# Paired row-tiled score matmuls over three PSUM banks, with the output projection batched per four steps into spare columns of the PV bank

A Trainium2 kernel in raw Bass, reviewed for correctness before it was run.

## The reference

~~~python
import numpy as np
import jax
import jax.numpy as jnp
def _softmax(x, axis=-1):
    return jax.nn.softmax(x, axis=axis)
def _gelu(x):
    return jax.nn.gelu(x, approximate=True)
def _silu(x):
    return jax.nn.silu(x)
def _sigmoid(x):
    return jax.nn.sigmoid(x)
def _layernorm(x, axis=-1, eps=1e-05):
    m = jnp.mean(x, axis=axis, keepdims=True)
    v = jnp.var(x, axis=axis, keepdims=True)
    return (x - m) / jnp.sqrt(v + eps)
def _scatter_add(tgt, idx, src, axis=0):
    return tgt.at[idx].add(src)
def _segment_sum(src, seg, n):
    return jax.ops.segment_sum(src, seg, n)
kernel_name = 'mk_xattn_ffn_d1_seqx_r8_7d4d0a'
def setup_inputs(seed: int=0):
    np.random.seed(seed)
    _w = jnp.asarray
    def _rec_inputs():
        import jax
        import jax.numpy as jnp
        _rk = jax.random.key(seed)
        x = -0.0002928 + 1 * jax.random.normal(jax.random.fold_in(_rk, 1), (32, 128, 128), jnp.float32)
        _lenS = 128 - jax.random.randint(jax.random.fold_in(_rk, 7), (32,), 0, max(1, 128 // 4) + 1, jnp.int32)
        _lenS2 = 128 - jax.random.randint(jax.random.fold_in(_rk, 8), (32,), 0, max(1, 128 // 4) + 1, jnp.int32)
        _ctx_1024P = jax.random.normal(jax.random.fold_in(_rk, 11), (32, 16, 128), jnp.float32)
        _ctx_1024c = jax.random.dirichlet(jax.random.fold_in(_rk, 511), 0.3 * jnp.ones((16,), jnp.float32), (32, 128))
        _ctx_1024t = jnp.einsum('bsk,bkd->bsd', _ctx_1024c, _ctx_1024P)
        _ctx_1024t = _ctx_1024t * jax.lax.rsqrt(jnp.mean(jnp.square(_ctx_1024t)) + 1e-12) * 0.953939
        ctx_1024 = -1.39393e-06 + 0.999914 * (_ctx_1024t + 0.3 * jax.random.normal(jax.random.fold_in(_rk, 611), (32, 128, 128), jnp.float32))
        return (x, ctx_1024)
    x, ctx_1024 = _rec_inputs()
    def _L0_xattn_setup():
        import jax, jax.numpy as jnp
        import numpy as np
        HEADS = 16
        DIM_HEAD = 64
        key = jax.random.key(seed)
        k1, k2, k3, k4 = jax.random.split(key, 4)
        b, sq, skv, dim = (2, 256, 256, 128)
        inner = HEADS * DIM_HEAD
        return {'x_q': jax.random.normal(k1, (b, sq, dim), dtype=jnp.float32), 'x_kv': jax.random.normal(k2, (b, skv, dim), dtype=jnp.float32), 'W_qkv': jax.random.normal(k3, (dim, 3 * inner), dtype=jnp.float32) * dim ** (-0.5), 'W_out': jax.random.normal(k4, (inner, dim), dtype=jnp.float32) * inner ** (-0.5), 'b_out': jnp.zeros((dim,), dtype=jnp.float32)}
    _L0_xattn_all = _L0_xattn_setup()
    _L0_xattn_in = {k: v for k, v in _L0_xattn_all.items() if k in ('W_qkv', 'W_out', 'b_out')}
    del _L0_xattn_all
    def _L0_ffn_setup():
        import jax, jax.numpy as jnp
        import numpy as np
        B, S, H = (1, 128, 128)
        E = 128
        NEXP = 16
        TOPK = 2
        ALPHA = 1.702
        LIMIT = 7.0
        def _moe_forward(x, Wg, bg, Wgu, bgu, Wd, bd):
            b, s, h = x.shape
            xt = x.reshape(-1, h)
            logits = xt @ Wg.T + bg
            top_vals, top_idx = jax.lax.top_k(logits, TOPK)
            rw = jax.nn.softmax(top_vals.astype(jnp.float32), axis=-1).astype(xt.dtype)
            onehot = jax.nn.one_hot(top_idx, NEXP, dtype=xt.dtype)
            cw = jnp.einsum('tk,tke->te', rw, onehot)
            gu = jnp.einsum('th,ehf->tef', xt, Wgu) + bgu[None]
            gate = gu[..., ::2]
            up = gu[..., 1::2]
            gate = jnp.minimum(gate, LIMIT)
            up = jnp.clip(up, -LIMIT, LIMIT)
            glu = gate * jax.nn.sigmoid(gate * ALPHA)
            gated = (up + 1.0) * glu
            out_e = jnp.einsum('tef,efh->teh', gated, Wd) + bd[None]
            out = jnp.einsum('teh,te->th', out_e, cw)
            return out.reshape(b, s, h)
        key = jax.random.key(seed)
        ks = jax.random.split(key, 8)
        hidden_states = jax.random.normal(ks[0], (B, S, H), dtype=jnp.float32)
        Wg = jax.random.normal(ks[1], (NEXP, H), dtype=jnp.float32) / np.sqrt(H)
        bg = jax.random.normal(ks[2], (NEXP,), dtype=jnp.float32) * 0.01
        Wgu = jax.random.normal(ks[3], (NEXP, H, 2 * E), dtype=jnp.float32) / np.sqrt(H)
        bgu = jax.random.normal(ks[4], (NEXP, 2 * E), dtype=jnp.float32) * 0.01
        Wd = jax.random.normal(ks[5], (NEXP, E, H), dtype=jnp.float32) / np.sqrt(E)
        bd = jax.random.normal(ks[6], (NEXP, H), dtype=jnp.float32) * 0.01
        return {'hidden_states': hidden_states, 'Wg': Wg, 'bg': bg, 'Wgu': Wgu, 'bgu': bgu, 'Wd': Wd, 'bd': bd}
    _L0_ffn_all = _L0_ffn_setup()
    _L0_ffn_in = {k: v for k, v in _L0_ffn_all.items() if k in ('Wg', 'bg', 'Wgu', 'bgu', 'Wd', 'bd')}
    del _L0_ffn_all
    return {'x': x, 'ctx_1024': ctx_1024, 'L0_xattn_W_qkv': _L0_xattn_in['W_qkv'], 'L0_xattn_W_out': _L0_xattn_in['W_out'], 'L0_xattn_b_out': _L0_xattn_in['b_out'], 'L0_ffn_Wg': _L0_ffn_in['Wg'], 'L0_ffn_bg': _L0_ffn_in['bg'], 'L0_ffn_Wgu': _L0_ffn_in['Wgu'], 'L0_ffn_bgu': _L0_ffn_in['bgu'], 'L0_ffn_Wd': _L0_ffn_in['Wd'], 'L0_ffn_bd': _L0_ffn_in['bd']}
def reference(x, ctx_1024, L0_xattn_W_qkv, L0_xattn_W_out, L0_xattn_b_out, L0_ffn_Wg, L0_ffn_bg, L0_ffn_Wgu, L0_ffn_bgu, L0_ffn_Wd, L0_ffn_bd):
    import jax
    import jax.numpy as jnp
    def _L0_xattn_ref(x_q, x_kv, W_qkv, W_out, b_out):
        import jax, jax.numpy as jnp
        import numpy as np
        HEADS = 16
        DIM_HEAD = 64
        b, sq, dim = x_q.shape
        skv = x_kv.shape[1]
        inner = HEADS * DIM_HEAD
        scale = DIM_HEAD ** (-0.5)
        qkv = jnp.concatenate([x_q, x_kv], axis=1) @ W_qkv
        q, k, v = jnp.split(qkv, 3, axis=-1)
        q = q[:, :sq].reshape(b, sq, HEADS, DIM_HEAD).transpose(0, 2, 1, 3)
        k = k[:, sq:].reshape(b, skv, HEADS, DIM_HEAD).transpose(0, 2, 1, 3)
        v = v[:, sq:].reshape(b, skv, HEADS, DIM_HEAD).transpose(0, 2, 1, 3)
        dots = jnp.einsum('bhqd,bhkd->bhqk', q, k) * scale
        attn = jax.nn.softmax(dots, axis=-1)
        out = jnp.einsum('bhqk,bhkd->bhqd', attn, v)
        out = out.transpose(0, 2, 1, 3).reshape(b, sq, inner)
        return out @ W_out + b_out
    def _L0_ffn_ref(hidden_states, Wg, bg, Wgu, bgu, Wd, bd):
        import jax, jax.numpy as jnp
        import numpy as np
        B, S, H = (1, 128, 128)
        E = 128
        NEXP = 16
        TOPK = 2
        ALPHA = 1.702
        LIMIT = 7.0
        def _moe_forward(x, Wg, bg, Wgu, bgu, Wd, bd):
            b, s, h = x.shape
            xt = x.reshape(-1, h)
            logits = xt @ Wg.T + bg
            top_vals, top_idx = jax.lax.top_k(logits, TOPK)
            rw = jax.nn.softmax(top_vals.astype(jnp.float32), axis=-1).astype(xt.dtype)
            onehot = jax.nn.one_hot(top_idx, NEXP, dtype=xt.dtype)
            cw = jnp.einsum('tk,tke->te', rw, onehot)
            gu = jnp.einsum('th,ehf->tef', xt, Wgu) + bgu[None]
            gate = gu[..., ::2]
            up = gu[..., 1::2]
            gate = jnp.minimum(gate, LIMIT)
            up = jnp.clip(up, -LIMIT, LIMIT)
            glu = gate * jax.nn.sigmoid(gate * ALPHA)
            gated = (up + 1.0) * glu
            out_e = jnp.einsum('tef,efh->teh', gated, Wd) + bd[None]
            out = jnp.einsum('teh,te->th', out_e, cw)
            return out.reshape(b, s, h)
        return _moe_forward(hidden_states, Wg, bg, Wgu, bgu, Wd, bd)
    x = x + _L0_xattn_ref(_layernorm(x, axis=-1), ctx_1024, L0_xattn_W_qkv, L0_xattn_W_out, L0_xattn_b_out)
    x = x + _L0_ffn_ref(_layernorm(x, axis=-1), L0_ffn_Wg, L0_ffn_bg, L0_ffn_Wgu, L0_ffn_bgu, L0_ffn_Wd, L0_ffn_bd)
    return x
_drawn_inputs = setup_inputs
def setup_inputs(seed=0):
    import zlib
    import numpy as np
    out = dict(_drawn_inputs(seed))
    spreads = {'L0_xattn_b_out': (0.0, 0.1)}
    factors = {'L0_ffn_bgu': 8.0, 'L0_ffn_bd': 8.0}
    for name, (base, spread) in spreads.items():
        noise = np.random.default_rng([zlib.crc32(name.encode()), seed]).standard_normal(out[name].shape)
        drawn = base * np.exp(spread * noise) if base else spread * noise
        out[name] = jnp.asarray(drawn.astype(out[name].dtype))
    for name, factor in factors.items():
        out[name] = (out[name] * factor).astype(out[name].dtype)
    return out
~~~

## The kernel before

This version passed the check below.

Parts that the change does not touch are left out, as marked.

~~~python
from contextlib import ExitStack
import concourse.bass as bass
from concourse import mybir
F32 = mybir.dt.float32
F16 = mybir.dt.float16
I32 = mybir.dt.int32
U32 = mybir.dt.uint32
ALU = mybir.AluOpType
ACT = mybir.ActivationFunctionType
AX = mybir.AxisListType
P = 128
HI, LO = 0, 1
TOP = 16.0
TINY = 1e-30
EPS = 1e-5
ALPHA = 1.702
LIMIT = 7.0
NOWHERE = 1 << 20
def xattn_moe_kernel(nc, x, ctx, W_qkv, W_out, b_out, Wg, bg, Wgu, bgu, Wd, bd, out):
    NB, S, D = x.shape
    INNER = W_out.shape[0]
    NE = Wg.shape[0]
    DH = 64
    NH = INNER // DH
    PAIRS = NB // 2
    QUADS = NH // 4
    STEPS = 2 * QUADS
    ALLQ = PAIRS * STEPS
    TOK = NB * S
    ROOM = TOK + P
    ROW = P + 2
    BLOCKS = 2 * TOK // P + NE
    BPAIRS = BLOCKS // 2
    NBUF = 12
    NZ = 6
    VW = DH + 2
    assert S == P and D == P and NE == 16 and STEPS == 8 and BLOCKS == 80
    places = nc.dram_tensor("places", [NE * ROOM + P, ROW], F32, kind="Internal").ap()
    results = nc.dram_tensor("results", [2 * TOK, D], F32, kind="Internal").ap()
    bias_gu_rows = nc.dram_tensor("bias_gu_rows", [2, 2, NE * P], F16, kind="Internal").ap()
    bias_d_rows = nc.dram_tensor("bias_d_rows", [2, NE * P], F16, kind="Internal").ap()
    es = ExitStack()
    with es:
        def sb(name, shape, dt=F32):
            return es.enter_context(nc.sbuf_tensor(name, shape, dt))
        def sem(name):
            return es.enter_context(nc.semaphore(name))
        banks = [es.enter_context(nc.psum_tensor(f"bank{i}", [P, 512], F32)) for i in range(8)]
        score_bank = banks[0:2]
        pt_bank, o_bank, qk_bank, misc_bank, ot_bank, out_bank = banks[2:8]
        first_bank = (qk_bank, pt_bank)
        first_v_bank = (misc_bank, o_bank)
        choice = misc_bank[:, 0:4]
        place_all = misc_bank[:, 64:96].rearrange("p (j e) -> p j e", j=2)
        x_sb = sb("x_sb", [P, NB, D])
        ctx_sb = sb("ctx_sb", [P, NB, D])
        stage = sb("stage", [P, 4096])
        w_qkv = sb("w_qkv", [P, 2, 3 * INNER], F16)
        w_out = sb("w_out", [P, 2, 8, D], F16)
        w_gu = sb("w_gu", [P, 2, NE, 256], F16)
        w_d = sb("w_d", [P, 2, NE, D], F16)
        bias_gu = sb("bias_gu", [2, NE, 256], F16)
# ... lines 63 to 96 left out
        shift = sb("shift", [P, 2])
        under = sb("under", [P, 2])
        zeros = sb("zeros", [P, 512])
        qkf = sb("qkf", [P, 2, 512])
        qk = sb("qk", [P, 2, 2, 2, 8, 256], F16)
        v = sb("v", [P, 2, 2, 2, NH, VW], F16)
        qmax = sb("qmax", [P, 2, 4])
        nbias = sb("nbias", [P, 2, 4])
        probs = sb("probs", [P, 2, 4, P])
        pT = sb("pT", [P, 2, 2, 512], F16)
        rsum = sb("rsum", [P, 4])
        o_nat = sb("o_nat", [P, 4, 256])
        oT = sb("oT", [P, 2, 2, 256], F16)
        stats2 = sb("stats2", [P, 2, 6])
        mv2 = sb("mv2", [P, 2, 2])
        var_eps2 = sb("var_eps2", [P, 2])
        rstd2 = sb("rstd2", [P, 2])
        y = sb("y", [P, 2, D])
        yT = sb("yT", [P, 256])
        logits = sb("logits", [P, 2, NE])
        best = sb("best", [P, 2, 8])
        best_at = sb("best_at", [P, 2, 8], U32)
        egap = sb("egap", [P, 2])
        onehot = sb("onehot", [P, 4, NE])
        chosen16 = sb("chosen16", [P, 2, NE], F16)
        picked = sb("picked", [P, 4, NE])
        slots = sb("slots", [P, 2, 4], U32)
        denom = sb("denom", [P, 2])
        payload = sb("payload", [P, 2, 2, 2, ROW])
        bT = sb("bT", [P, 2, 2, 2, P], F16)
        gate = sb("gate", [P, 2, 2, P])
        up = sb("up", [P, 2, 2, P])
        sig = sb("sig", [P, 2, 2, P])
        glu = sb("glu", [P, 2, P])
        hidden = sb("hidden", [P, 2, 2, P])
        hT = sb("hT", [P, 2, 2, 256], F16)
        z = sb("z", [P, NZ, 2, P])
        blocks_f = sb("blocks_f", [P, 6, NE])
        blocks_i = sb("blocks_i", [P, NE], I32)
        table_f = sb("table_f", [P, 4])
        GROUPS = (BLOCKS + 2 + 5) // 6
        experts_row = sb("experts_row", [1, 6 * GROUPS])
        packing = sb("packing", [1, GROUPS])
        expert_groups = sb("expert_groups", [1, GROUPS], I32)
        block_starts = sb("block_starts", [1, P // 2], I32)
        first_starts = sb("first_starts", [1, P // 2])
        ends = sb("ends", [1, NE], I32)
# ... lines 144 to 166 left out
        def wait_alone(eng, name, value):
            wait(eng, name, value)
            if not isinstance(value, int):
                eng.sem_inc(s["carrier"], 1)
        def live(p, r, lag):
            return not isinstance(p, int) or 0 <= p * STEPS + r - lag < ALLQ
        def pair_live(q):
            return not isinstance(q, int) or 0 <= q < PAIRS
        USES = {"YT": -2, "LG": -2, "V0": 1, "V1": 1, "RANK": -2, "PREP": 2, "V2": 1, "V3": 1}
        ORDER = list(USES)
        SPREADS = {(0, "LG"): (2, 1), (0, "RANK"): (3, 2), (PAIRS - 2, "PREP"): (5, 2)}
# ... lines 178 to 183 left out
        FIRST, LAST = 2, PAIRS - 2
        DIRECT = (1, 4)
        VIA = [t for t in range(8) if t not in DIRECT]
        def copied_before(q, t):
            return (q - 1) * len(VIA) + sum(k < t for k in VIA)
        def direct_before(q, t):
            return (q - 1) * len(DIRECT) + sum(k < t for k in DIRECT)
        def qk_item(par, t, half):
            which, blk = (t % 4) // 2, 4 * (t // 4) + 2 * (t % 2)
            return qk[:, par, which, half, blk:blk + 2, :]
# ... lines 194 to 196 left out
        STAGES = 5
# ... lines 198 to 226 left out
        def _(sp):
# ... lines 228 to 255 left out
            for half in range(2):
                sp.dma_start(bias_gu[half:half + 1].rearrange("o e (c f) -> o e c f", c=2),
                             bias_gu_rows[half:half + 1].rearrange("o c (e f) -> o e c f", e=NE)).then_inc(s["bias_in"], 16)
                sp.dma_start(bias_d[half:half + 1].rearrange("o e f -> o (e f)"), bias_d_rows[half:half + 1]).then_inc(s["bias_in"], 16)
            sp.wait_ge(s["blank_ok"], 2)
            sp.dma_start(places[NE * ROOM:NE * ROOM + P, :], blank[:, :]).then_inc(s["blank_in"], 16)
# ... lines 262 to 287 left out
        def _(act):
# ... lines 289 to 291 left out
            act.dma_start(bg_bc[:, :], bg.rearrange("(o d) -> o d", o=1).broadcast_to([P, NE])).then_inc(s["in_small"], 16)
            act.dma_start(wg_nat[:, :], Wg).then_inc(s["in_small"], 16)
            act.dma_start(bgu_sb[:, :], bgu.rearrange("e (k f) -> (e k) f", k=8)).then_inc(s["in_small"], 16)
            act.dma_start(bd_sb[:, :], bd.rearrange("e (k f) -> (e k) f", k=8)).then_inc(s["in_small"], 16)
# ... lines 296 to 307 left out
            for c in range(3):
                third = slice(c * INNER, (c + 1) * INNER)
                nc.scalar.activation(w_qkv[:, HI, third], stage[:, third], ACT.Copy, scale=scale_to[:, 0:1]).then_inc(s["w_hi"], 1)
                if c == 0:
                    act.wait_ge(s["prep_mm"], 1)
                    nc.scalar.activation(xT[:, 0, HI, :], misc_bank[:, :], ACT.Copy).then_inc(s["prep_hi"], 1)
                    scale_ctx(1)
            def copy_qk(q, par, t):
                wait(act, "qk_mm", q * 8 + t + 1)
                if t in DIRECT:
                    wait(act, "score_mm", q * 8 - 8)
                    nc.scalar.activation(qk_item(par, t, HI).rearrange("p i n -> p (i n)"), qk_bank[:, :],
                                         ACT.Copy).then_inc(s["act_high"], 1)
                else:
                    k = copied_before(q, t)
                    wait(act, "qk_split", k - 1)
                    nc.scalar.activation(qkf[:, k % 2, :], qk_bank[:, :], ACT.Copy).then_inc(s["qk_copied"], 1)
            def v_high(q, par, k, bank=misc_bank):
                wait(act, "v_mm", q * 4 + k + 1)
                wait(act, "pv_mm", q * 8 - 12 + 4 * (k // 2))
                nc.scalar.activation(v[:, par, HI, k // 2, 8 * (k % 2):8 * (k % 2) + 8, 0:DH],
                                     bank[:, :].rearrange("p (h d) -> p h d", h=8), ACT.Copy).then_inc(s["v_hi"], 1)
            for t in range(8):
                act.wait_ge(s["qk_mm"], t + 1)
                nc.scalar.activation(qk_item(0, t, HI).rearrange("p i n -> p (i n)"), first_bank[t % 2][:, :],
                                     ACT.Copy).then_inc(s["first_high"], 1)
                if t >= 4:
                    v_high(0, 0, t - 4, first_v_bank[t % 2])
                if t == 5:
                    act.wait_ge(s["prep_mm"], 2)
                    nc.scalar.activation(xT[:, 1, HI, :], ot_bank[:, :], ACT.Copy).then_inc(s["prep_hi"], 1)
            exp_scale, bias_scale = act.alloc_register("exp_scale"), act.alloc_register("bias_scale")
            act.wait_ge(s["factors"], 1)
# ... lines 341 to 351 left out
                                         scale=scale_to[:, 3:4]).then_inc(s["d_hi"], 1)
                k = gu_chunk(p, r)
                if k is not None:
                    act.wait_ge(s["scales2"], 2)
                    e4, half = slice(4 * (k % 4), 4 * (k % 4) + 4), k // 4
                    nc.scalar.activation(w_gu[:, HI, e4, half * P:(half + 1) * P], gu_stage[:, half, e4], ACT.Copy,
                                         scale=scale_to[:, 5:6]).then_inc(s["gu_hi"], 1)
            def steps(p, par):
                for r in range(STEPS):
                    n = p * STEPS + r
                    if live(p, r, 6):
                        wait(act, "ot_mm", n - 5)
                        wait(act, "out_mm", n - 7)
                        nc.scalar.activation(oT[:, r % 2, HI, :], ot_bank[:, 0:256], ACT.Copy).then_inc(s["ot_hi"], 1)
                    if live(p, r, 1):
                        b = (r + 1) % 2
                        wait(act, "qmax_ok", n)
                        nc.scalar.activation(nbias[:, b, :], qmax[:, b, :], ACT.Copy, scale=bias_scale).then_inc(s["nbias_ok"], 1)
                        wait(act, "nbias_ok", n)
                        wait(act, "pt_mm", n - 2)
                        for k in range(4):
                            last = nc.scalar.activation(probs[:, b, k, :], score_bank[b][:, k * P:(k + 1) * P],
                                                        ACT.Exp, bias=nbias[:, b, k:k + 1], scale=exp_scale)
                        last.then_inc(s["exp_ok"], 1)
                    if r == (4 if p == PAIRS + 1 else 5) and pair_live(p - 2):
                        wait(act, "best_ok", p * 2 - 2)
                        wait(act, "wgt2_ok", p - 2)
                        for j in range(2):
                            nc.scalar.activation(egap[:, j:j + 1], best[:, j, 0:1], ACT.Exp, bias=best[:, j, 1:2],
                                                 scale=-1.0).then_inc(s["egap_ok"], 1)
                    if live(p, r, 2):
                        wait(act, "pt_mm", n - 1)
                        wait(act, "pv_mm", n - 3)
                        nc.scalar.activation(pT[:, r % 2, HI, :], pt_bank[:, :], ACT.Copy).then_inc(s["pt_hi"], 1)
                    if pair_live(p + 1):
                        copy_qk(p + 1, 1 - par, r)
# ... lines 388 to 393 left out
                    if ORDER[r] == "PREP" and pair_live(p + 2):
                        wait(act, "prep_mm", p + 3)
                        nc.scalar.activation(xT[:, par, HI, :], misc_bank[:, :], ACT.Copy).then_inc(s["prep_hi"], 1)
                    if ORDER[r] == "YT" and pair_live(p - 2):
                        wait(act, "yT_mm", p - 1)
                        nc.scalar.activation(yT[:, :], misc_bank[:, 0:256], ACT.Copy).then_inc(s["misc_free"], 1)
                    if isinstance(p, int):
                        weights_high(p, r)
# ... lines 402 to 405 left out
            def expert_steps(q, u, i):
# ... lines 407 to 412 left out
                if block_live(q, 0):
                    wait(act, "t_mm", q + 1)
                    wait(act, "gu_mm", q - 1)
                    nc.scalar.activation(bT[:, u % 2].rearrange("p a b c -> p (a b c)"), t_bank[u % 2][:, 0:512],
                                         ACT.Copy).then_inc(s["t_ok"], 1)
                if block_live(q, 3):
                    wait(act, "ht_mm", q - 2)
                    wait(act, "d_mm", q - 4)
                    nc.scalar.activation(hT[:, (u + 1) % 2, HI, :], ht_bank[(u + 1) % 2][:, 0:256], ACT.Copy).then_inc(s["ht_hi"], 1)
                if block_live(q, 1):
                    wait(act, "gate_ok", q)
                    wait(act, "glu_ok", q - 2)
                    nc.scalar.activation(sig[:, (u + 1) % 2], gate[:, (u + 1) % 2], ACT.Sigmoid, scale=ALPHA).then_inc(s["sig_ok"], 1)
            over_blocks(act, expert_steps)
            for g in range(NB // 4):
# ... lines 428 to 431 left out
        def _(pool):
            nc.gpsimd.memset(ident[:, :], 0.0).then_inc(s["zeroed"], 1)
            nc.gpsimd.memset(ident16[:, :], 0.0).then_inc(s["zeroed"], 1)
            nc.gpsimd.memset(ones16[:, :], 1.0).then_inc(s["zeroed"], 1)
# ... lines 436 to 444 left out
            nc.gpsimd.memset(v[:, :, HI, :, :, DH:VW], 1.0).then_inc(s["ones_v"], 1)
            nc.gpsimd.memset(v[:, :, LO, :, :, DH:VW], 0.0).then_inc(s["ones_v"], 1)
            def inverse_root(ready, count, mean_var, ve, rs, done, adds):
                wait_alone(pool, ready, count)
# ... lines 449 to 471 left out
            def split_qk(q, par, t):
# ... lines 473 to 475 left out
                if t == 0:
                    wait(pool, "score_mm", q * 8 - 8)
                nc.gpsimd.tensor_tensor(qk_item(par, t, HI), each, zeros[:, :].rearrange("p (i n) -> p i n", i=2),
                                        ALU.add).then_inc(s["qk_high"], 1)
                wait(pool, "qk_high", k + 1)
                nc.gpsimd.tensor_tensor(qk_item(par, t, LO), each, qk_item(par, t, HI), ALU.subtract).then_inc(s["qk_split"], 1)
            inverse_root("stat_agg", 4, mv, var_eps, rstd, "rstd_ok", 2)
            pool.wait_ge(s["in_small"], 16 * 5)
# ... lines 484 to 551 left out
        def _(dve):
# ... lines 553 to 566 left out
            def row_maxima(bank, n):
# ... lines 568 to 570 left out
                dve.wait_ge(s["row_max_ok"], spreads[0])
                nc.vector.tensor_scalar(diag[0:n, 0:n], ident[0:n, 0:n], row_max[0:n, 0:1], None, ALU.mult).then_inc(s["diag_ok"], 1)
                dve.wait_ge(s["spread_mm"], spreads[0])
            def make_scales(a, b, name):
# ... lines 575 to 584 left out
            def prep_rows(q):
                wait(dve, "rstd_ok", q + 1)
                wait(dve, "prep_mm", q)
                for j in range(2):
                    nc.vector.tensor_scalar(xhat[:, 0, j, :], x_sb[:, q * 2 + j, :], mv[:, j, 0:1], rstd[:, j:j + 1],
                                            ALU.subtract, ALU.mult).then_inc(s["xhat_ok"], 1)
            def prep_low(q, par, bank=misc_bank):
                wait(dve, "prep_hi", q + 1)
                nc.vector.tensor_tensor(xT[:, par, LO, :], bank[:, :], xT[:, par, HI, :], ALU.subtract).then_inc(s["misc_free"], 1)
            def v_low(q, par, k, bank=misc_bank):
                wait(dve, "v_hi", q * 4 + k + 1)
                heads = slice(8 * (k % 2), 8 * (k % 2) + 8)
# ... lines 597 to 635 left out
            for t in range(4, 8):
                first_low(t)
                if t == 4:
                    link(nc.vector.tensor_tensor(fac[:, 4:5], fac[:, 1:2], scale_from[:, 0:1], ALU.mult))
                    link(nc.vector.tensor_scalar(fac[:, 0:1], fac[:, 4:5], DH ** -0.5, None, ALU.mult))
                    nc.vector.tensor_scalar(fac[:, 2:3], fac[:, 4:5], -DH ** -0.5, None, ALU.mult).then_inc(s["factors"], 1)
                v_low(0, 0, t - 4, first_v_bank[t % 2])
                if t == 5:
                    prep_low(1, 1, ot_bank)
            def largest_of(p, item):
                first, n = SPREADS[p, item]
                row_maxima(misc_bank, n)
                nc.vector.tensor_reduce(top[:, first:first + 1], misc_bank[:, P:P + n], AX.X, ALU.max).then_inc(s["misc_free"], 1)
                dve.wait_ge(s["misc_free"], misc_before(p, item) + 1)
            def with_bias(p, item):
                a = SPREADS[p, item][0]
                largest_of(p, item)
                make_scales(a, a + 1, "scales2")
                dve.wait_ge(s["scales2"], 1 if a == 3 else 2)
            def split(hi, lo, src, scale):
                link(nc.vector.tensor_scalar(hi, src, scale, None, ALU.mult))
                nc.vector.scalar_tensor_tensor(out=lo, in0=src, scalar=scale, in1=hi,
                                               op0=ALU.mult, op1=ALU.subtract).then_inc(s["bias_half"], 1)
            dve.wait_ge(s["in_small"], 16 * 5)
            b_up = bgu_sb[:, :].rearrange("p (f c) -> p f c", c=2)[:, :, 1]
            link(nc.vector.tensor_scalar(b_up, b_up, 1.0, None, ALU.add))
            dve.wait_ge(s["wgT_mm"], 1)
            nc.vector.tensor_copy(wg_T[:, :], out_bank[:, 0:NE]).then_inc(s["wgT_ok"], 1)
            def weights_low(p, r):
                if (p, r) == (0, 0):
                    dve.wait_ge(s["in_wo"], 16 * 8)
                    magnitude(2, stage[:, 3 * INNER:4096])
                    largest_of(0, "LG")
                    make_scales(2, 3, "scales")
                    dve.wait_ge(s["scales"], 2)
                    link(nc.vector.tensor_tensor(fac[:, 3:4], fac[:, 1:2], scale_from[:, 2:3], ALU.mult))
                if (p, r) == (0, 2):
                    dve.wait_ge(s["wo_hi"], 1)
                    nc.vector.scalar_tensor_tensor(out=w_out[:, LO].rearrange("p b n -> p (b n)"), in0=stage[:, 3 * INNER:4096],
                                                   scalar=scale_to[:, 2:3], in1=w_out[:, HI].rearrange("p b n -> p (b n)"),
                                                   op0=ALU.mult, op1=ALU.subtract).then_inc(s["wo_lo"], 1)
                if (p, r) == (0, 3):
                    dve.wait_ge(s["in_wd"], 16)
# ... lines 679 to 699 left out
                k = gu_chunk(p, r)
                if k is not None:
                    e4, half = slice(4 * (k % 4), 4 * (k % 4) + 4), k // 4
                    dve.wait_ge(s["gu_hi"], k + 1)
                    nc.vector.scalar_tensor_tensor(out=w_gu[:, LO, e4, half * P:(half + 1) * P], in0=gu_stage[:, half, e4],
                                                   scalar=scale_to[:, 5:6], in1=w_gu[:, HI, e4, half * P:(half + 1) * P],
                                                   op0=ALU.mult, op1=ALU.subtract).then_inc(s["gu_lo"], 1)
            def steps(p, par):
                for r in range(STEPS):
                    n = p * STEPS + r
                    if live(p, r, 6):
                        wait(dve, "ot_hi", n - 5)
                        nc.vector.tensor_tensor(oT[:, r % 2, LO, :], ot_bank[:, 0:256], oT[:, r % 2, HI, :],
                                                ALU.subtract).then_inc(s["ot_lo"], 1)
                    if live(p, r, 0):
                        wait(dve, "score_mm", n + 1)
                        nc.vector.tensor_reduce(qmax[:, r % 2, :], score_bank[r % 2][:, :].rearrange("p (h k) -> p h k", h=4),
                                                AX.X, ALU.max).then_inc(s["qmax_ok"], 1)
                    if r in (2, 6) and pair_live(p - 1):
                        j = r // 4
                        wait(dve, "out_mm", p * 8 - 4 + 4 * j)
                        wait(dve, "x_bias", p * 2)
                        row = x_sb[:, p * 2 - 2 + j, :]
                        nc.vector.scalar_tensor_tensor(out=row, in0=out_bank[:, 0:P], scalar=fac[:, 3:4], in1=row,
                                                       op0=ALU.mult, op1=ALU.add).then_inc(s["x1_ok"], 1)
                    if r == 2 and pair_live(p - 2):
                        wait_alone(dve, "misc_free", misc_before(p, "V0"))
                        wait(dve, "egap_ok", p * 2 - 4)
                        for j in range(2):
                            nc.vector.max(best[:, j, :], logits[:, j, :]).then_inc(s["best_ok"], 1)
                    if r == 6 and pair_live(p - 1):
                        for j in range(2):
                            wait_alone(dve, "x1_ok", p * 2 - 1 + j)
                            nc.vector.bn_stats(stats2[:, j, :], x_sb[:, p * 2 - 2 + j, :]).then_inc(s["stat2"], 1)
                    if live(p, r, 2):
                        wait(dve, "pt_hi", n - 1)
                        nc.vector.tensor_tensor(pT[:, r % 2, LO, :], pt_bank[:, :], pT[:, r % 2, HI, :],
                                                ALU.subtract).then_inc(s["pt_lo"], 1)
                    if live(p, r, 3):
                        wait(dve, "pv_mm", n - 2)
                        nc.vector.reciprocal(rsum[:, :], o_bank[:, 0:4 * (DH + 1)].rearrange("p (h w) -> p h w", h=4)[:, :, DH]).then_inc(s["rsum_ok"], 1)
                    if pair_live(p + 1) and r in DIRECT:
                        wait(dve, "act_high", direct_before(p + 1, r) + 1)
# ... lines 743 to 772 left out
                    if live(p, r, 3):
                        wait(dve, "rsum_ok", n - 2)
                        wait(dve, "ot_mm", n - 6)
                        nc.vector.tensor_tensor(o_nat[:, (r - 3) % 4, :].rearrange("p (h d) -> p h d", h=4),
                                                o_bank[:, 0:4 * (DH + 1)].rearrange("p (h w) -> p h w", h=4)[:, :, 0:DH],
                                                rsum[:, :].unsqueeze(2).to_broadcast([P, 4, DH]), ALU.mult).then_inc(s["o_ok"], 1)
                    if ORDER[r] == "RANK" and pair_live(p - 2):
                        wait(dve, "rank_mm", p - 1)
                        now = next_place[:, par, :]
                        nc.vector.tensor_tensor(place_all, misc_bank[:, 0:2 * NE].rearrange("p (j e) -> p j e", j=2),
                                                now.unsqueeze(1).to_broadcast([P, 2, NE]), ALU.add).then_inc(s["place_ok"], 1)
                        nc.vector.tensor_tensor(next_place[:, 1 - par, :], misc_bank[:, 2 * NE:3 * NE], now, ALU.add).then_inc(s["next_ok"], 1)
                        wait(dve, "place_ok", p - 1)
                        nc.vector.tensor_tensor(picked[:, :, :].rearrange("p (j k) e -> p j k e", j=2),
# ... lines 787 to 832 left out
            link(nc.vector.tensor_scalar(table_f[:, 1:2], table_f[:, 1:2], float(NE * ROOM // P), None, ALU.min))
            nc.vector.tensor_scalar(table_f[:, 0:1], table_f[:, 0:1], float(NE - 1), None, ALU.min).then_inc(s["table_cols"], 1)
            dve.wait_ge(s["table_mm"], 1)
            starts = table_bank[0:1, P:2 * P].rearrange("o (b t) -> o b t", t=2)
# ... lines 837 to 848 left out
            def expert_steps(q, u, i):
                if block_live(q, 2):
                    wait(dve, "sig_ok", q - 1)
                    wait(dve, "h_ok", q - 2)
                    nc.vector.tensor_tensor(glu[:, :, :], gate[:, u % 2], sig[:, u % 2], ALU.mult).then_inc(s["glu_ok"], 1)
                    wait(dve, "glu_ok", q - 1)
                    wait(dve, "ht_mm", q - 3)
                    nc.vector.scalar_tensor_tensor(out=hidden[:, u % 2], in0=up[:, u % 2], scalar=1.0 - LIMIT,
                                                   in1=glu[:, :, :], op0=ALU.max, op1=ALU.mult).then_inc(s["h_ok"], 1)
                if block_live(q, 1):
# ... lines 859 to 861 left out
                    bank = gu_bank[b][:, :].rearrange("p (t c f) -> p t c f", t=2, c=2)
                    nc.vector.tensor_scalar(gate[:, b], bank[:, :, 0, :], scale_from[:, 5:6], LIMIT, ALU.mult, ALU.min).then_inc(s["gate_ok"], 1)
                    nc.vector.tensor_scalar(up[:, b], bank[:, :, 1, :], scale_from[:, 5:6], 1.0 + LIMIT, ALU.mult, ALU.min).then_inc(s["up_ok"], 1)
                if block_live(q, 3):
                    wait(dve, "ht_hi", q - 2)
# ... lines 867 to 877 left out
        def _(pe):
            def three(dst, a_hi, a_lo, b_hi, b_lo, start=True, stop=True):
                nc.tensor.matmul(dst, a_hi, b_hi, start=start, stop=False)
                nc.tensor.matmul(dst, a_hi, b_lo, start=False, stop=False)
                return nc.tensor.matmul(dst, a_lo, b_hi, start=False, stop=stop)
            def prep(q, bank=misc_bank):
                wait(pe, "xhat_ok", q * 2 + 2)
                wait(pe, "ctx_ok", q + 1)
# ... lines 886 to 888 left out
                last.then_inc(s["prep_mm"], 1)
            def project_qk(q, par, t, bank=qk_bank):
                which, blk = (t % 4) // 2, 4 * (t // 4) + 2 * (t % 2)
                src = slice(which * 256, which * 256 + 256)
# ... lines 893 to 904 left out
                last.then_inc(s["qk_mm"], 1)
            def project_v(par, k, bank=misc_bank):
                tok = slice(256 + (k // 2) * P, 256 + (k // 2) * P + P)
                cols = slice(2 * INNER + (k % 2) * 512, 2 * INNER + (k % 2) * 512 + 512)
                three(bank[:, :], xT[:, par, HI, tok], xT[:, par, LO, tok], w_qkv[:, HI, cols], w_qkv[:, LO, cols]
                      ).then_inc(s["v_mm"], 1)
            spreads = [0]
            def spread(bank, first, n):
                spreads[0] += 1
                pe.wait_ge(s["absmax"], first + n)
                nc.tensor.transpose(bank[0:n, 0:P], largest[:, first:first + n], ident[:, :]).then_inc(s["largest_mm"], 1)
                pe.wait_ge(s["diag_ok"], spreads[0])
                nc.tensor.matmul(bank[:, P:P + n], ones2[0:n, :], diag[0:n, 0:n], start=True, stop=True).then_inc(s["spread_mm"], 1)
            pe.wait_ge(s["consts"], 7)
            spread(score_bank[0], 0, 2)
            pe.wait_ge(s["in_small"], 16 * 5)
            nc.tensor.transpose(out_bank[:, 0:NE], wg_nat[:, :], ident[0:NE, 0:NE]).then_inc(s["wgT_mm"], 1)
            prep(0)
            wait(pe, "misc_free", 1)
            for t in range(8):
                pe.wait_ge(s["w_lo"], min(t // 2 + 1, 3))
                project_qk(0, 0, t, first_bank[t % 2])
                if t >= 4:
                    wait(pe, "misc_free", max(t - 4, 1))
                    project_v(0, t - 4, first_v_bank[t % 2])
                if t == 5:
                    prep(1, ot_bank)
            pe.wait_ge(s["ones_v"], 2)
            def scores(par, r, n):
                j, half, odd = r // 4, (r // 2) % 2, r % 2
                rows, tok = slice(64 * odd, 64 * odd + 64), slice(j * P, j * P + P)
                wait(pe, "exp_ok", n - 1)
                for k in range(4):
                    a = [qk[rows, par, 0, h, 4 * half + k, tok] for h in range(2)]
                    b = [qk[rows, par, 1, h, 4 * half + k, tok] for h in range(2)]
                    last = three(score_bank[r % 2][:, k * P:(k + 1) * P], a[HI], a[LO], b[HI], b[LO])
                last.then_inc(s["score_mm"], 1)
            def steps(p, par):
                for r in range(STEPS):
                    if isinstance(p, int) and (p, r) == (1, 0):
                        pe.wait_ge(s["wgT_ok"], 1)
                    n = p * STEPS + r
                    if live(p, r, 0):
                        if r in (0, 2):
                            if p == 0:
                                wait(pe, "first_split", 4 + 2 * r)
                            else:
                                wait(pe, "qk_split", copied_before(p, 4 + 2 * r))
                                wait(pe, "act_split", direct_before(p, 4 + 2 * r))
                        scores(par, r, n)
                    if live(p, r, 2):
                        wait(pe, "exp_ok", n - 1)
                        wait(pe, "pt_lo", n - 2)
                        for k in range(4):
                            last = nc.tensor.transpose(pt_bank[:, k * P:(k + 1) * P], probs[:, r % 2, k, :], ident[:, :])
# ... lines 960 to 978 left out
                                last = nc.tensor.matmul(misc_bank[:, at:at + NE], ones16[:, :], c0, start=False, stop=True)
                            last.then_inc(s["rank_mm"], 1)
                        elif item == "YT":
                            wait(pe, "y_ok", p * 2 - 2)
                            for j in range(2):
                                last = nc.tensor.transpose(misc_bank[:, j * P:(j + 1) * P], y[:, j, :], ident[:, :])
                            last.then_inc(s["yT_mm"], 1)
                        else:
                            for j in range(2):
                                last = nc.tensor.matmul(misc_bank[:, j * NE:(j + 1) * NE], yT[:, j * P:(j + 1) * P], wg_T[:, :],
                                                        start=True, stop=True)
                            last.then_inc(s["lg_mm"], 1)
                    if live(p, r, 3):
                        vp = par if r >= 3 else 1 - par
                        rr = (r - 3) % STEPS
                        j, half, odd = rr // 4, (rr // 2) % 2, rr % 2
                        wait(pe, "pt_lo", n - 2)
                        wait(pe, "o_ok", n - 3)
                        if r == 3 and isinstance(p, int) and p < 2:
                            wait(pe, "misc_free", 6 if p == 0 else misc_before(0, "V3") + 1)
                        for k in range(4):
                            head, tok = 8 * half + 2 * k + odd, slice(k * P, k * P + P)
                            last = three(o_bank[:, k * (DH + 1):(k + 1) * (DH + 1)], pT[:, (r + 1) % 2, HI, tok], pT[:, (r + 1) % 2, LO, tok],
                                         v[:, vp, HI, j, head, 0:DH + 1], v[:, vp, LO, j, head, 0:DH + 1])
                        last.then_inc(s["pv_mm"], 1)
                    if live(p, r, 5):
                        wait(pe, "o_ok", n - 4)
                        wait(pe, "ot_lo", n - 5)
                        for k in range(2):
                            last = nc.tensor.transpose(ot_bank[:, k * P:(k + 1) * P], o_nat[:, (r - 5) % 4, k * P:(k + 1) * P], ident[:, :])
                        last.then_inc(s["ot_mm"], 1)
                    if live(p, r, 6):
                        wait(pe, "ot_lo", n - 5)
                        if isinstance(p, int) and (p, r) == (0, 6):
                            pe.wait_ge(s["wo_lo"], 1)
                        if r % 4 == 2:
                            wait(pe, "x1_ok", p * 2 - 1 + r // 4)
                        for k in range(2):
                            blk = 2 * ((r - 6) % 4) + k
                            last = three(out_bank[:, 0:P], oT[:, r % 2, HI, k * P:(k + 1) * P], oT[:, r % 2, LO, k * P:(k + 1) * P],
                                         w_out[:, HI, blk, :], w_out[:, LO, blk, :], start=(blk == 0), stop=(blk == 7))
                        last.then_inc(s["out_mm"], 1)
            over_pairs(pe, steps)
            pe.wait_ge(s["table_cols"], 1)
            for c in range(2):
                last = nc.tensor.matmul(table_bank[0:1, c * P:(c + 1) * P], table_f[:, c:c + 1], ident[:, :], start=True, stop=True)
            last.then_inc(s["table_mm"], 1)
            def fill(bank, n):
                for k in range(n):
                    nc.tensor.matmul(bank[:, :], ones16[:, :], w_qkv[:, HI, 0:512], start=True, stop=True)
            fill(banks[2], 52)
            pe.wait_ge(s["table_ok"], 2)
            pe.wait_ge(s["gu_lo"], 8)
            pe.wait_ge(s["bias_in"], 16 * 4)
# ... lines 1033 to 1088 left out
_INS = ["x", "ctx_1024", "L0_xattn_W_qkv", "L0_xattn_W_out", "L0_xattn_b_out", "L0_ffn_Wg", "L0_ffn_bg",
        "L0_ffn_Wgu", "L0_ffn_bgu", "L0_ffn_Wd", "L0_ffn_bd"]
def kernel(**inputs):
# ... lines 1092 to 1097 left out
    for name in _INS:
        a = _np.ascontiguousarray(inputs[name])
        arrays[f"in_{name}_dram"] = a
        args.append(nc.dram_tensor(f"in_{name}_dram", a.shape, _mybir.dt.from_np(a.dtype), kind="ExternalInput").ap())
    shape = inputs["x"].shape
    args.append(nc.dram_tensor("out_0_dram", shape, _mybir.dt.float32, kind="ExternalOutput").ap())
# ... lines 1104 to 1107 left out
~~~

## The change

The change issues the scores of two consecutive steps together, alternating the two 64-row halves of the PE array into different PSUM banks so that the row tiles overlap. This needs a third score bank, so the bank of the output projection is given up. Its result moves to columns 384:512 of `o_bank`, and the projection of four steps runs as one uninterrupted accumulation group from an eight-slot `oT` ring. The ring shares SBUF with `gate`, `up`, `sig` and `hidden`, which are used only in the expert phase.

~~~diff
--- before.py
+++ after.py
@@ -45,10 +45,11 @@
             return es.enter_context(nc.sbuf_tensor(name, shape, dt))
         def sem(name):
             return es.enter_context(nc.semaphore(name))
         banks = [es.enter_context(nc.psum_tensor(f"bank{i}", [P, 512], F32)) for i in range(8)]
-        score_bank = banks[0:2]
-        pt_bank, o_bank, qk_bank, misc_bank, ot_bank, out_bank = banks[2:8]
+        score_bank = (banks[0], banks[1], banks[7])
+        pt_bank, o_bank, qk_bank, misc_bank, ot_bank = banks[2:7]
+        out_part = o_bank[:, 384:512]
         first_bank = (qk_bank, pt_bank)
         first_v_bank = (misc_bank, o_bank)
         choice = misc_bank[:, 0:4]
         place_all = misc_bank[:, 64:96].rearrange("p (j e) -> p j e", j=2)
@@ -105,9 +106,11 @@
         probs = sb("probs", [P, 2, 4, P])
         pT = sb("pT", [P, 2, 2, 512], F16)
         rsum = sb("rsum", [P, 4])
         o_nat = sb("o_nat", [P, 4, 256])
-        oT = sb("oT", [P, 2, 2, 256], F16)
+        shared = sb("shared", [P, 4, 512])
+        oT = shared[:, :, :].rearrange("p a b -> p (a b)").bitcast(F16).rearrange("p (s h n) -> p s h n", s=8, h=2)
+        gate, up, sig, hidden = (shared[:, k, :].rearrange("p (a b c) -> p a b c", a=2, b=2) for k in range(4))
         stats2 = sb("stats2", [P, 2, 6])
         mv2 = sb("mv2", [P, 2, 2])
         var_eps2 = sb("var_eps2", [P, 2])
         rstd2 = sb("rstd2", [P, 2])
@@ -123,13 +126,9 @@
         slots = sb("slots", [P, 2, 4], U32)
         denom = sb("denom", [P, 2])
         payload = sb("payload", [P, 2, 2, 2, ROW])
         bT = sb("bT", [P, 2, 2, 2, P], F16)
-        gate = sb("gate", [P, 2, 2, P])
-        up = sb("up", [P, 2, 2, P])
-        sig = sb("sig", [P, 2, 2, P])
         glu = sb("glu", [P, 2, P])
-        hidden = sb("hidden", [P, 2, 2, P])
         hT = sb("hT", [P, 2, 2, 256], F16)
         z = sb("z", [P, NZ, 2, P])
         blocks_f = sb("blocks_f", [P, 6, NE])
         blocks_i = sb("blocks_i", [P, NE], I32)
@@ -360,18 +359,18 @@
                 for r in range(STEPS):
                     n = p * STEPS + r
                     if live(p, r, 6):
                         wait(act, "ot_mm", n - 5)
-                        wait(act, "out_mm", n - 7)
-                        nc.scalar.activation(oT[:, r % 2, HI, :], ot_bank[:, 0:256], ACT.Copy).then_inc(s["ot_hi"], 1)
+                        wait(act, "out_mm", (n - 6) // 4 - 1)
+                        nc.scalar.activation(oT[:, (n - 6) % 8, HI, :], ot_bank[:, 0:256], ACT.Copy).then_inc(s["ot_hi"], 1)
                     if live(p, r, 1):
                         b = (r + 1) % 2
                         wait(act, "qmax_ok", n)
                         nc.scalar.activation(nbias[:, b, :], qmax[:, b, :], ACT.Copy, scale=bias_scale).then_inc(s["nbias_ok"], 1)
                         wait(act, "nbias_ok", n)
                         wait(act, "pt_mm", n - 2)
                         for k in range(4):
-                            last = nc.scalar.activation(probs[:, b, k, :], score_bank[b][:, k * P:(k + 1) * P],
+                            last = nc.scalar.activation(probs[:, b, k, :], score_bank[(n - 1) % 3][:, k * P:(k + 1) * P],
                                                         ACT.Exp, bias=nbias[:, b, k:k + 1], scale=exp_scale)
                         last.then_inc(s["exp_ok"], 1)
                     if r == (4 if p == PAIRS + 1 else 5) and pair_live(p - 2):
                         wait(act, "best_ok", p * 2 - 2)
@@ -659,9 +658,9 @@
             dve.wait_ge(s["in_small"], 16 * 5)
             b_up = bgu_sb[:, :].rearrange("p (f c) -> p f c", c=2)[:, :, 1]
             link(nc.vector.tensor_scalar(b_up, b_up, 1.0, None, ALU.add))
             dve.wait_ge(s["wgT_mm"], 1)
-            nc.vector.tensor_copy(wg_T[:, :], out_bank[:, 0:NE]).then_inc(s["wgT_ok"], 1)
+            nc.vector.tensor_copy(wg_T[:, :], score_bank[2][:, 0:NE]).then_inc(s["wgT_ok"], 1)
             def weights_low(p, r):
                 if (p, r) == (0, 0):
                     dve.wait_ge(s["in_wo"], 16 * 8)
                     magnitude(2, stage[:, 3 * INNER:4096])
@@ -708,20 +707,21 @@
                 for r in range(STEPS):
                     n = p * STEPS + r
                     if live(p, r, 6):
                         wait(dve, "ot_hi", n - 5)
-                        nc.vector.tensor_tensor(oT[:, r % 2, LO, :], ot_bank[:, 0:256], oT[:, r % 2, HI, :],
+                        nc.vector.tensor_tensor(oT[:, (n - 6) % 8, LO, :], ot_bank[:, 0:256], oT[:, (n - 6) % 8, HI, :],
                                                 ALU.subtract).then_inc(s["ot_lo"], 1)
                     if live(p, r, 0):
                         wait(dve, "score_mm", n + 1)
-                        nc.vector.tensor_reduce(qmax[:, r % 2, :], score_bank[r % 2][:, :].rearrange("p (h k) -> p h k", h=4),
+                        nc.vector.tensor_reduce(qmax[:, r % 2, :], score_bank[n % 3][:, :].rearrange("p (h k) -> p h k", h=4),
                                                 AX.X, ALU.max).then_inc(s["qmax_ok"], 1)
                     if r in (2, 6) and pair_live(p - 1):
                         j = r // 4
-                        wait(dve, "out_mm", p * 8 - 4 + 4 * j)
+                        wait(dve, "out_mm", p * 2 - 1 + j)
+                        wait(dve, "pv_mm", min(n - 3, ALLQ))
                         wait(dve, "x_bias", p * 2)
                         row = x_sb[:, p * 2 - 2 + j, :]
-                        nc.vector.scalar_tensor_tensor(out=row, in0=out_bank[:, 0:P], scalar=fac[:, 3:4], in1=row,
+                        nc.vector.scalar_tensor_tensor(out=row, in0=out_part, scalar=fac[:, 3:4], in1=row,
                                                        op0=ALU.mult, op1=ALU.add).then_inc(s["x1_ok"], 1)
                     if r == 2 and pair_live(p - 2):
                         wait_alone(dve, "misc_free", misc_before(p, "V0"))
                         wait(dve, "egap_ok", p * 2 - 4)
@@ -917,9 +917,9 @@
                 nc.tensor.matmul(bank[:, P:P + n], ones2[0:n, :], diag[0:n, 0:n], start=True, stop=True).then_inc(s["spread_mm"], 1)
             pe.wait_ge(s["consts"], 7)
             spread(score_bank[0], 0, 2)
             pe.wait_ge(s["in_small"], 16 * 5)
-            nc.tensor.transpose(out_bank[:, 0:NE], wg_nat[:, :], ident[0:NE, 0:NE]).then_inc(s["wgT_mm"], 1)
+            nc.tensor.transpose(score_bank[2][:, 0:NE], wg_nat[:, :], ident[0:NE, 0:NE]).then_inc(s["wgT_mm"], 1)
             prep(0)
             wait(pe, "misc_free", 1)
             for t in range(8):
                 pe.wait_ge(s["w_lo"], min(t // 2 + 1, 3))
@@ -930,22 +930,25 @@
                 if t == 5:
                     prep(1, ot_bank)
             pe.wait_ge(s["ones_v"], 2)
             def scores(par, r, n):
-                j, half, odd = r // 4, (r // 2) % 2, r % 2
-                rows, tok = slice(64 * odd, 64 * odd + 64), slice(j * P, j * P + P)
+                j, half = r // 4, (r // 2) % 2
+                tok = slice(j * P, j * P + P)
                 wait(pe, "exp_ok", n - 1)
+                if n == 2:
+                    pe.wait_ge(s["wgT_ok"], 1)
                 for k in range(4):
-                    a = [qk[rows, par, 0, h, 4 * half + k, tok] for h in range(2)]
-                    b = [qk[rows, par, 1, h, 4 * half + k, tok] for h in range(2)]
-                    last = three(score_bank[r % 2][:, k * P:(k + 1) * P], a[HI], a[LO], b[HI], b[LO])
-                last.then_inc(s["score_mm"], 1)
+                    for a, b in ((HI, HI), (HI, LO), (LO, HI)):
+                        for odd in range(2):
+                            rows = slice(64 * odd, 64 * odd + 64)
+                            mm = nc.tensor.matmul(score_bank[(n + odd) % 3][:, k * P:(k + 1) * P], qk[rows, par, 0, a, 4 * half + k, tok],
+                                                  qk[rows, par, 1, b, 4 * half + k, tok], start=(a, b) == (HI, HI), stop=(a, b) == (LO, HI))
+                            if k == 3 and (a, b) == (LO, HI):
+                                mm.then_inc(s["score_mm"], 1)
             def steps(p, par):
                 for r in range(STEPS):
-                    if isinstance(p, int) and (p, r) == (1, 0):
-                        pe.wait_ge(s["wgT_ok"], 1)
                     n = p * STEPS + r
-                    if live(p, r, 0):
+                    if r % 2 == 0 and live(p, r, 0):
                         if r in (0, 2):
                             if p == 0:
                                 wait(pe, "first_split", 4 + 2 * r)
                             else:
@@ -987,8 +990,26 @@
                             for j in range(2):
                                 last = nc.tensor.matmul(misc_bank[:, j * NE:(j + 1) * NE], yT[:, j * P:(j + 1) * P], wg_T[:, :],
                                                         start=True, stop=True)
                             last.then_inc(s["lg_mm"], 1)
+                    if live(p, r, 5):
+                        wait(pe, "o_ok", n - 4)
+                        wait(pe, "ot_lo", n - 5)
+                        for k in range(2):
+                            last = nc.tensor.transpose(ot_bank[:, k * P:(k + 1) * P], o_nat[:, (r - 5) % 4, k * P:(k + 1) * P], ident[:, :])
+                        last.then_inc(s["ot_mm"], 1)
+                    if r % 4 == 1 and live(p, r, 6):
+                        wait(pe, "ot_lo", n - 5)
+                        if p == 1:
+                            pe.wait_ge(s["wo_lo"], 1)
+                        wait(pe, "o_ok", min(n - 3, ALLQ))
+                        wait(pe, "x1_ok", p * 2 - 2 + r // 4)
+                        for m in range(n - 9, n - 5):
+                            for k in range(2):
+                                blk = 2 * (m % 4) + k
+                                last = three(out_part, oT[:, m % 8, HI, k * P:(k + 1) * P], oT[:, m % 8, LO, k * P:(k + 1) * P],
+                                             w_out[:, HI, blk, :], w_out[:, LO, blk, :], start=(blk == 0), stop=(blk == 7))
+                        last.then_inc(s["out_mm"], 1)
                     if live(p, r, 3):
                         vp = par if r >= 3 else 1 - par
                         rr = (r - 3) % STEPS
                         j, half, odd = rr // 4, (rr // 2) % 2, rr % 2
@@ -1000,25 +1021,8 @@
                             head, tok = 8 * half + 2 * k + odd, slice(k * P, k * P + P)
                             last = three(o_bank[:, k * (DH + 1):(k + 1) * (DH + 1)], pT[:, (r + 1) % 2, HI, tok], pT[:, (r + 1) % 2, LO, tok],
                                          v[:, vp, HI, j, head, 0:DH + 1], v[:, vp, LO, j, head, 0:DH + 1])
                         last.then_inc(s["pv_mm"], 1)
-                    if live(p, r, 5):
-                        wait(pe, "o_ok", n - 4)
-                        wait(pe, "ot_lo", n - 5)
-                        for k in range(2):
-                            last = nc.tensor.transpose(ot_bank[:, k * P:(k + 1) * P], o_nat[:, (r - 5) % 4, k * P:(k + 1) * P], ident[:, :])
-                        last.then_inc(s["ot_mm"], 1)
-                    if live(p, r, 6):
-                        wait(pe, "ot_lo", n - 5)
-                        if isinstance(p, int) and (p, r) == (0, 6):
-                            pe.wait_ge(s["wo_lo"], 1)
-                        if r % 4 == 2:
-                            wait(pe, "x1_ok", p * 2 - 1 + r // 4)
-                        for k in range(2):
-                            blk = 2 * ((r - 6) % 4) + k
-                            last = three(out_bank[:, 0:P], oT[:, r % 2, HI, k * P:(k + 1) * P], oT[:, r % 2, LO, k * P:(k + 1) * P],
-                                         w_out[:, HI, blk, :], w_out[:, LO, blk, :], start=(blk == 0), stop=(blk == 7))
-                        last.then_inc(s["out_mm"], 1)
             over_pairs(pe, steps)
             pe.wait_ge(s["table_cols"], 1)
             for c in range(2):
                 last = nc.tensor.matmul(table_bank[0:1, c * P:(c + 1) * P], table_f[:, c:c + 1], ident[:, :], start=True, stop=True)
~~~

## The check

The check is the build for the chip, then a run in the instruction-level simulator with its race detector on. The run must end, and the outputs must be finite and agree with the reference within bounds. The ways it can end:

A. it passes
B. a data race: two accesses to the same memory (SBUF, PSUM or DRAM) that nothing orders, a PSUM bank conflict among them
C. a semaphore race: a wait that different increments can meet, or an increment or clear that is not ordered with a wait and can change what the wait sees
D. deadlock or hang: instructions wait on each other for ever, whether the build finds the cycle, the simulator stops, or the run times out
E. NaN or inf turns up in an output or on the way
F. wrong values: finite, but they differ from the reference by more than the check allows
G. a read of memory that was never written or still holds another tile's data, or an access out of bounds
H. the build refuses the kernel: no space, an operand or instruction that the hardware rules do not allow, or a check of the builder such as low-precision accumulation
I. the chip stops the program with an error

## The review, before the run

Below, n = 8p + r, and a count of m on a per-step semaphore means that steps 0..m-1 are done.

**Score banks: safe.**
- At even n, PE writes banks n%3 and (n+1)%3, last used by steps n-3 and n-2. `wait(pe, "exp_ok", n - 1)` covers both.
- Each bank takes one row tile at a time, and its groups run one after another. The two `score_mm` increments come in step order.
- Bank 7 first holds the `wg_T` transpose. `if n == 2: pe.wait_ge(s["wgT_ok"], 1)` protects it, and DVE makes that copy before its steps.
- `qmax` keeps two slots, and scores(n+1) no longer waits for exp(n-1). DVE step n still waits `pt_hi` ≥ n-1, which ACT raises after nbias(n-1). The slot is therefore free before qmax(n+1).

**`oT` ring: safe.**
- Slot (n-6)%8 was last read by group (n-14)//4. The ACT wait `(n - 6) // 4 - 1` is exactly that group's completion count.
- PE reads steps n-9..n-6 after `ot_lo` ≥ n-5.
- 4 × 512 fp32 equals 8 × 2 × 256 fp16 in bytes. The expert-phase views are written only behind later PE matmuls.

**Out group: counts are right.**
- It fires at r = 1 and r = 5 for p = 1..16, giving 32 increments. DVE waits for 2p-1+j.
- `x1_ok` ≥ 2p-2+r//4 covers the previous reader of `out_part`.
- All 24 matmuls are contiguous, so a PV `start` cannot break the accumulation. Later PV starts clear written-bits but not data.
- The last x1 read precedes `table_cols`, for which PE waits before the expert phase.

**Sharing of `o_bank`: least trust.** PV writes columns 0:260 and `out_part` is 384:512. The bytes are disjoint but the bank and partitions are the same. The Trainium skill's PSUM page says that a TensorE write and a VectorE read of one bank and quadrant collide even at disjoint columns. Every PE write and DVE read of this bank must therefore be ordered.

- Out group against DVE reads of PV: `wait(pe, "o_ok", min(n - 3, ALLQ))` covers step n-4, the last PV issued before it. Safe.
- x1 against earlier PV: `wait(dve, "pv_mm", min(n - 3, ALLQ))` covers only PV of step n-4. DVE already waited for that count in the previous step's reciprocal, so this wait adds nothing.
- x1 against PV of step n-3, which PE issues in the same step n: not closed.

With p = 2, r = 2, n = 18, DVE waits `out_mm` ≥ 3 and `pv_mm` ≥ 15, then reads `out_part`. PE step 18 issues PV of step 15, which would raise `pv_mm` to 16. Its gates are `pt_lo` ≥ 16 and `o_ok` ≥ 15, both raised in DVE step 17, before x1.

The preceding `ot` transposes wait for `ot_lo` ≥ 13. DVE raises that in step 18, but ahead of `qmax` and x1. No PE instruction between the out group and this PV waits on `x1_ok`, and x1 does not wait for this PV. The two are unordered.

The pattern recurs at every r = 2 and r = 6 while PV is live. A count of n-2 in the x1 wait would close it: the next PV needs `o_ok` ≥ n-2, which DVE raises after x1. The previous code had a bank of its own for this result.

**Deadlock.** `ot` and the out group now precede PV in PE order. Their waits need only DVE step n-1 and the first operation of DVE step n, which in turn need only PE work that stands ahead of them in PE order. No cycle was found.

**Build.** `score_bank[n % 3]` and `min(n - 3, ALLQ)` need n to be a Python integer, or a symbol that folds. `over_pairs` is not shown, and `isinstance(p, int)` hints at symbolic trips. The size-changing `bitcast` is a lesser doubt.

**Numerics.** The same three products per block are summed in the same order.

Chances: A 20%, B 60%, C 2%, D 4%, E 1%, F 2%, G 1%, H 9%, I 1%.

Forecast: B

## The result

The version failed with a data race.

~~~text
PsumBankConflict: PSUM bank conflict (core 0): PE WRITE(bank3) and the earlier DVE READ(bank3) both use PSUM bank 3, partitions 0-31, and nothing orders them: the earlier instruction is DVE instruction #125 and engine PE is only synchronized with DVE instructions through #123. Two engines may not access one 2048-byte PSUM bank within the same 32-partition quadrant at the same time, reads included and whether or not their bytes overlap (here partitions 0-127 on DVE and 0-127 on PE): the bank is one single-ported RAM per partition and the hardware does not arbitrate. On trn2 the NEFF runs to completion and NRT reports TRAINIUM_NC_ERROR_TYPE_PSUM_COLLISION (NRT_EXEC_COMPLETED_WITH_ERR, code 1004), a colliding read can return corrupted data and a colliding Activation or DVE write is mostly dropped; measured for every pairing of a PE write, an Activation read or write and a DVE read or write in one block, clean across quadrants and across banks. Order the two with a semaphore wait, or put them on different banks. (neuron-cc's scheduler fences such pairs, in a pass concourse does not run; Tile serializes the accesses to each PSUM bank.)
Prior Instruction I-5900 : DVE TensorScalarPtr wait:S[s_x_bias]>=2 out=[dt.float32@x_sb_set:[[4096, 128], [1, 128]]] in=[dt.float32@bank3_set+384:[[512, 128], [1, 128]], dt.float32@fac_set+3:[[8, 128], [1, 1]], dt.float32@x_sb_set:[[4096, 128], [1, 128]]] op0=AluOpType.mult reverse0=False op1=AluOpType.add reverse1=False apply_transpose=False is_tensor_scalar_addr=False is_scalar_tensor_tensor=True is_tensor_tensor_scan=False negate_second_output=False  update:S[s_x1_ok]++1
Current Instruction I-9393 :  PE Matmult wait:S[s_o_ok]>=7 out=[dt.float32@bank3_set:[[512, 128], [1, 65]]] in=[dt.float16@v_set+1650:[[8448, 128], [1, 65]], dt.float16@pT_set+1024:[[2048, 128], [1, 128]]] start_tensor_calc=True stop_tensor_calc=False tile_size=(128, 128) tile_position=(0, 0) 
~~~

## The repair

A later version passed the same check. Against the failing version:

~~~diff
--- before.py
+++ after.py
@@ -1009,18 +1009,20 @@
                                 last = three(out_part, oT[:, m % 8, HI, k * P:(k + 1) * P], oT[:, m % 8, LO, k * P:(k + 1) * P],
                                              w_out[:, HI, blk, :], w_out[:, LO, blk, :], start=(blk == 0), stop=(blk == 7))
                         last.then_inc(s["out_mm"], 1)
                     if live(p, r, 3):
                         vp = par if r >= 3 else 1 - par
                         rr = (r - 3) % STEPS
                         j, half, odd = rr // 4, (rr // 2) % 2, rr % 2
                         wait(pe, "pt_lo", n - 2)
                         wait(pe, "o_ok", n - 3)
+                        if r in (2, 6) and pair_live(p - 1):
+                            wait(pe, "x1_ok", p * 2 - 1 + r // 4)
                         if r == 3 and isinstance(p, int) and p < 2:
                             wait(pe, "misc_free", 6 if p == 0 else misc_before(0, "V3") + 1)
                         for k in range(4):
                             head, tok = 8 * half + 2 * k + odd, slice(k * P, k * P + P)
                             last = three(o_bank[:, k * (DH + 1):(k + 1) * (DH + 1)], pT[:, (r + 1) % 2, HI, tok], pT[:, (r + 1) % 2, LO, tok],
                                          v[:, vp, HI, j, head, 0:DH + 1], v[:, vp, LO, j, head, 0:DH + 1])
                         last.then_inc(s["pv_mm"], 1)
             over_pairs(pe, steps)
             pe.wait_ge(s["table_cols"], 1)
~~~

## Why

The fault is that `out_part = o_bank[:, 384:512]` puts the output projection into the bank that PV writes, and nothing orders the DVE read of it against the next PV.

**The two instructions, counted out.**
- The DVE instruction is the residual update that raises `x1_ok`. Its wait `S[s_x_bias]>=2` is `p * 2`, so p = 1. It addresses `x_sb` at offset 0, so row `p * 2 - 2 + j` is 0 and j = 0. That gives r = 2 and n = 10. Its source is `bank3_set+384`, which is `out_part`.
- The PE instruction waits `S[s_o_ok]>=7`, which is `n - 3` for n = 10, in the same step. It is the first matmul of PV for step 7. There rr = 7, j = 1 and, for k = 0, head = 9, and 16·66 + 9·66 = 1650, the printed `v_set` offset. The `pT` offset 1024 is slot 1, from `(r + 1) % 2`. It writes columns 0 to 64 of the same bank.

**Why nothing orders them.** On the DVE side, `wait(dve, "pv_mm", min(n - 3, ALLQ))` asks for 7, so PV of steps 0 to 6 is done. PV of step 7 is the eighth and is not covered.

On the PE side, this PV waits `pt_lo` ≥ 8 and `o_ok` ≥ 7, both raised in DVE step 9. The `ot` transposes before it wait `ot_lo` ≥ 5, which DVE raises at the top of step 10. After that come `qmax` and only then the update.

So PE knows DVE only up to a point shortly before the update. This fits the message, which gives #125 for the read and #123 for the last synchronisation. That #123 is the `ot_lo` subtraction is likely but not printed.

The column ranges are disjoint. The checker's rule is per bank and 32-partition quadrant, so that does not help. By the same counts, as far as the printed lines show, the pattern stands at r = 2 for p = 1 to 16 and at r = 6 for p = 1 to 15. The result prints one report.

In the version before, the projection had `out_bank`, a bank that PV never wrote, so no such edge was needed.

**The repair.** It adds two lines ahead of the PV matmuls: `if r in (2, 6) and pair_live(p - 1):` and `wait(pe, "x1_ok", p * 2 - 1 + r // 4)`. The update for (p, j) is number 2(p-1) + j + 1 = 2p - 1 + j, so the wait names exactly that update. At p = 1, r = 2 it asks for 1.

PV of step n-3 now starts only after the read. The existing `pv_mm` wait already puts PV of step n-4 before the read, so both neighbours are ordered.

This is a cure, since it adds the missing edge. It makes no cycle: the update's own waits on PE name an out group and a PV that both stand earlier in PE order, and it precedes the DVE reciprocal that waits for the new PV. All other lines in the repair's print are context.

The review's alternative, `n - 2` in the DVE wait, would put the update after PV of step n-3. It was not run.

The evidence does not settle whether the two accesses would overlap in time on a chip. It also does not show the effect on speed.

## On a chip

It can do harm on a chip. The Trainium skill's page on PSUM says that a TensorE write and a VectorE read in one bank and quadrant collide even at disjoint columns, that the run ends with status 1004, and that the colliding read mostly returns wrong data, which here would go into `x_sb`. Whether the two overlap in a given run depends on timing that nothing shown measures.

## The review in hindsight

The review forecast B and named the pair that the tool reported: the read of `out_part` against PV of step n-3. The deciding step was to treat disjoint columns as one shared bank and then to check the update against each PV around it, instead of accepting the added `pv_mm` wait. It counted that this wait "covers only PV of step n-4" and "adds nothing". It then listed the gates of the next PV and found that all are raised before the update.

Its worked case was p = 2, n = 18. The tool's report is one pair earlier, at p = 1, n = 10, with the same arithmetic. The remark that `ot_lo` is raised "ahead of `qmax` and x1" fits the gap between #123 and #125.

Its proposed remedy differs from the repair, which holds back PE instead of DVE, and was not run. The chance it kept for a refused build did not come about.

## What to carry to other kernels

When a result moves into spare columns of a PSUM bank that another stream writes, treat the bank and its quadrants as the shared object, not the bytes. For each read of that result, and for each other engine that uses the bank, name that engine's last access before the read and its first access after it, reads included, and find a wait for both sides. A wait added ahead of the read covers the writes that its count names, not the ones after them; count whether an earlier wait on that engine already implied it. A buffer that loses its own bank needs an edge, direct or through a chain of waits, from its reader to every later access by another engine to the same quadrants of the new one.
